# Four residual graph layers with layer norm, adjacency sums and attention

A Trainium2 kernel in raw Bass, and a series of changes to it. Each change is traced through the code, then its result is given.

The kernel keeps `x` in `xs` and runs four residual layers over it; the 320 columns of `small`, `N % 512 == 0` and the step `j == 30` fix `NB` at 32, so `NQ` is 4 and `NG` is 8. In layer 0 the tensor engine transposes `adj` in quarters through banks 0 to 3 of `ps`, the scalar engine copies them to `at16` as scaled F16, and the sync queue stores them in `at_dram` for the later layers. In layers 0, 1 and 3 the aggregations are matmuls of those tiles with values split into `val_hi` and `val_lo`, while the vector engine computes the statistics, the degree sums in `deg` and the residual adds. Layer 2 works in groups of four blocks: `scores` fill banks 4 to 7, `exps` reads them, `attention` builds `p_t`, `p_hi` and `p_lo`, `weighted` accumulates in banks 0 to 3, and `results2` writes the result to `xs`. Each engine has its own queue, written with `steps` or `Fori`, and named semaphores with rising counts order every hand-over.

## The inputs

The reference program's inputs, by name, type and shape:

~~~text
x: float32 [4096, 256]
adj: float32 [4096, 4096]
L0_gnn_W: float32 [256, 256]
L0_gnn_b: float32 [256]
L1_gnn_weight: float32 [256, 256]
L2_gnn_weight: float32 [256, 256]
L2_gnn_bias: float32 [256]
~~~

## The kernel

This version passes the check below.

~~~python
import concourse.bass as bass
from concourse import mybir
from contextlib import ExitStack
P = 128
F32 = mybir.dt.float32
F16 = mybir.dt.float16
I32 = mybir.dt.int32
ALU = mybir.AluOpType
ACT = mybir.ActivationFunctionType
AX = mybir.AxisListType
RMAX = bass.bass_isa.ReduceOp.max
LN_EPS = 1e-5
ATTN_EPS = 1e-8
NORM_EPS = 1e-8
HEAD_EPS = 1e-12
ASC = 2.0 ** 14
VSC = 16.0
EXPONENT_BITS = 0x7F800000
SEMS = """w_loaded b_loaded bias_loaded wmax_part wmax_all p2_clamped p2_masked p2_inv thr_step scaled_w
ident_zero ident_f ident_16 ones_set half_set
deg_zero part_sum at_ready0 acc_done0 y_saved row_saved deg_added
cnt_ready cnt_step deg_step f0_ready cnt1_ready dinv_ready s1_ready r3_clamped r3_ready f3_a f3_b f3_c f3_ready
relu1 epi_done1 acc_done1 x_biased
sumsq_ready ss_clamped inv_ready hn_ready tn_done hnhi_ready hnt_ready s_done exp_done p_done phi_done p_ready
pv_done rden_ready rsc_ready epi_done2 acc_done3 epi_done3 out_stored x1_ready""".split()
PREP_SEMS = "bn_done aggr_done var_ready rstd_ready xn_ready tp_done ht_ready o_done s_ready hi_ready val_ready".split()
def since(eng, sem, count):
    if isinstance(count, int) and count <= 0:
        return
    eng.wait_ge(sem, count)
def steps(eng, n, unroll, lag, body):
    head = -(-(lag + 2) // unroll) * unroll
    for k in range(head):
        body(k, k % unroll, lambda d, k=k: 0 <= k - d < n)
    if n > head:
        with eng.Fori(head, n - unroll + 1, unroll) as k0:
            for u in range(unroll):
                body(k0 + u, u, lambda d: True)
    for k in range(max(n, head), n + lag):
        body(k, k % unroll, lambda d, k=k: 0 <= k - d < n)
def gnn_kernel(nc, x, adj, w0, b0, w1, w2, bias2, out):
    N, D = x.shape
    NB = N // P
    C = D // P
    GB = 4
    NG = NB // GB
    TQ = 8
    NQ = NB // TQ
    assert D == 256 and N % 512 == 0
    x_v = x.rearrange("(t p) d -> p t d", p=P)
    adj_v = adj.rearrange("(t p) j -> t p j", p=P)
    out_v = out.rearrange("(t p) d -> t p d", p=P)
    at_dram = nc.dram_tensor("at_dram", (NB, P, N), F16, kind="Internal").ap()
    with ExitStack() as ctx:
        def sb(name, shape, dt):
            return ctx.enter_context(nc.sbuf_tensor(name, shape, dt))
        sem = {n: ctx.enter_context(nc.semaphore(n)) for n in SEMS}
        prep = [{n: ctx.enter_context(nc.semaphore(f"{n}_{l}")) for n in PREP_SEMS} for l in range(4)]
        x_loaded = [ctx.enter_context(nc.semaphore(f"x_loaded{i}")) for i in range(4)]
        adj_loaded = [ctx.enter_context(nc.semaphore(f"adj_loaded{i}")) for i in range(2)]
        tq_done = ctx.enter_context(nc.semaphore("tq_done"))
        at_stored = [ctx.enter_context(nc.semaphore(f"at_stored{i}")) for i in range(2)]
        a1_loaded = [ctx.enter_context(nc.semaphore(f"a1_loaded{i}")) for i in range(4)]
        a2_loaded = [ctx.enter_context(nc.semaphore(f"a2_loaded{i}")) for i in range(2)]
        a3_loaded = [ctx.enter_context(nc.semaphore(f"a3_loaded{i}")) for i in range(4)]
        xs = sb("xs", [P, NB, D], F32)
        HW = D + 2
        val_hi = [sb(f"val_hi{i}", [P, NB, HW], F16) for i in range(2)]
        val_lo = [sb(f"val_lo{i}", [P, NB, D], F16) for i in range(2)]
        hnt = sb("hnt", [P, 2, C, N], F16)
        y0 = hnt[:, :, :, :].rearrange("p a c n -> p (a c n)").bitcast(F32).rearrange("p (t d) -> p t d", d=D)
        ring = sb("ring", [P, 8 * N], F16)
        stage = [ring[:, i * 2 * N:(i + 1) * 2 * N].bitcast(F32) for i in range(2)]
        at16 = [ring[:, (4 + i) * N:(5 + i) * N] for i in range(2)]
        b0_bc = ring[:, 6 * N:6 * N + 2 * D].bitcast(F32)
        slot1 = [ring[:, i * N:(i + 1) * N] for i in range(4)]
        slot3 = [ring[:, (4 + i) * N:(5 + i) * N] for i in range(4)]
        group = [ring[:, 4 * N:8 * N].rearrange("p (b j i) -> p b j i", b=GB, i=P),
                 ring[:, 0:4 * N].rearrange("p (b j i) -> p b j i", b=GB, i=P)]
        w_all = sb("w_all", [P, 3 * C * D], F32)
        w = w_all[:, :].rearrange("p (l c d) -> p l c d", l=3, c=C)
        e_t = [w_all[:, i * 512:(i + 1) * 512] for i in range(2)]
        p_t = w_all[:, 1024:1536]
        xns = sb("xns", [P, 2 * D], F32)
        xn = [xns[:, i * D:(i + 1) * D] for i in range(2)]
        hs = sb("hs", [P, 4 * D], F32)
        ht = [hs[:, i * D:(i + 1) * D] for i in range(2)]
        s32 = [hs[:, (2 + i) * D:(3 + i) * D] for i in range(2)]
        p_hi = [hs[:, i * 256:(i + 1) * 256].bitcast(F16) for i in range(2)]
        p_lo = [hs[:, (2 + i) * 256:(3 + i) * 256].bitcast(F16) for i in range(2)]
        bias_bc = sb("bias_bc", [P, D], F32)
        ident_f = sb("ident_f", [P, P], F32)
        ident_16 = sb("ident_16", [P, P], F16)
        small = sb("small", [P, 320], F32)
        taken = [0]
        def col(n):
            taken[0] += n
            return small[:, taken[0] - n:taken[0]]
        deg = col(NB)
        part = col(NB)
        row = col(NB)
        f0 = col(NB)
        dinv = col(NB)
        s1 = col(NB)
        f3 = col(NB)
        half = col(NB)
        bn = [col(6) for _ in range(2)]
        mv = [col(2) for _ in range(2)]
        ve = [col(1) for _ in range(2)]
        rstd = [col(1) for _ in range(2)]
        ss = [col(1) for _ in range(2)]
        ssm = [col(1) for _ in range(2)]
        inv = [col(1) for _ in range(2)]
        rden = col(GB)
        rsc = col(GB)
        wpart = col(4)
        wmax = col(4)
        p2 = col(3)
        p2i = col(3)
        thr = col(1)
        carrier = col(1)
        cnt = part
        tmp = deg
        assert taken[0] <= 320
        ps = ctx.enter_context(nc.psum_tensor("ps", [P, 8, 512], F32))
        block = ctx.enter_context(nc.Block())
        @block.sync
        def _(sp):
            for l, wl in enumerate((w0, w1, w2)):
                sp.dma_start(w[:, l, :, :], wl.rearrange("(c p) d -> p c d", p=P)).then_inc(sem["w_loaded"], 16)
            sp.dma_start(b0_bc, b0.partition_broadcast(P)).then_inc(sem["b_loaded"], 16)
            for i in range(4):
                q = NB // 4
                sp.dma_start(xs[:, i * q:(i + 1) * q, :], x_v[:, i * q:(i + 1) * q, :]).then_inc(x_loaded[i], 16)
            sp.dma_start(bias_bc[:, :], bias2.partition_broadcast(P)).then_inc(sem["bias_loaded"], 16)
            def load_and_store(k, u, live):
                if live(0):
                    since(sp, tq_done, (k - 1) * NQ)
                    sp.dma_start(stage[u], adj_v[k, :, :]).then_inc(adj_loaded[u], 16)
                if live(2):
                    sp.wait_ge(sem["at_ready0"], (k - 1) * NQ)
                    sp.dma_start(at_dram[k - 2, :, :], at16[u]).then_inc(at_stored[u], 16)
            steps(sp, NB, 2, 2, load_and_store)
            for i in range(2):
                sp.wait_ge(at_stored[i], NB // 2 * 16)
            sp.wait_ge(sem["acc_done0"], NB)
            sp.wait_ge(sem["deg_added"], NB)
            def load1(k, u, live):
                since(sp, sem["acc_done1"], k - 3)
                sp.dma_start(slot1[u], at_dram[k, :, :]).then_inc(a1_loaded[u], 16)
                if isinstance(k, int) and k == 3:
                    sp.dma_start(group[0], at_dram[0:GB, :, :].rearrange("b p (j i) -> p b j i", i=P)).then_inc(a2_loaded[0], 16)
            steps(sp, NB, 4, 0, load1)
            sp.wait_ge(sem["acc_done1"], NB)
            sp.dma_start(group[1], at_dram[GB:2 * GB, :, :].rearrange("b p (j i) -> p b j i", i=P)).then_inc(a2_loaded[1], 16)
            with sp.Fori(2, NG - 1, 2) as g0:
                for u in range(2):
                    sp.wait_ge(sem["p_done"], (g0 + u - 1) * NB)
                    src = at_dram.rearrange("(g b) p (j i) -> g p b j i", b=GB, i=P)[g0 + u, :, :, :, :]
                    sp.dma_start(group[u], src).then_inc(a2_loaded[u], 16)
            sp.wait_ge(sem["p_done"], (NG - 1) * NB)
            def load3(k, u, live):
                since(sp, sem["acc_done3"], k - 3)
                sp.dma_start(slot3[u], at_dram[k, :, :]).then_inc(a3_loaded[u], 16)
            steps(sp, NB, 4, 0, load3)
        @block.gpsimd
        def _(pool):
            pool.memset(ident_f[:, :], 0.0).then_inc(sem["ident_zero"], 1)
            pool.memset(ident_16[:, :], 0.0).then_inc(sem["ident_zero"], 1)
            pool.memset(half, -0.5).then_inc(sem["half_set"], 1)
            for i in range(2):
                pool.memset(val_hi[i][:, :, D:D + 1], 1.0).then_inc(sem["ones_set"], 1)
            pool.wait_ge(sem["ident_zero"], 2)
            pool.affine_select(out=ident_f[:, :], in_=ident_f[:, :], compare_op=ALU.not_equal, fill=1.0,
                               base=0, pattern=[[-1, P]], channel_multiplier=1).then_inc(sem["ident_f"], 1)
            pool.affine_select(out=ident_16[:, :], in_=ident_16[:, :], compare_op=ALU.not_equal, fill=ASC,
                               base=0, pattern=[[-1, P]], channel_multiplier=1).then_inc(sem["ident_16"], 1)
            pool.wait_ge(sem["wmax_part"], 4)
            pool.partition_all_reduce(wmax, wpart, P, RMAX).then_inc(sem["wmax_all"], 1)
            pool.wait_ge(sem["half_set"], 1)
            def rstds(l):
                def body(k, u, live):
                    pool.wait_ge(prep[l]["var_ready"], k + 1)
                    nc.gpsimd.tensor_tensor(rstd[u], ve[u], half[:, 0:1], ALU.pow).then_inc(prep[l]["rstd_ready"], 1)
                return body
            steps(pool, NB, 2, 0, rstds(0))
            pool.wait_ge(sem["cnt1_ready"], 1)
            nc.gpsimd.tensor_tensor(dinv, dinv, half, ALU.pow).then_inc(sem["dinv_ready"], 1)
            pool.wait_ge(sem["r3_clamped"], 1)
            nc.gpsimd.tensor_tensor(f3, f3, half, ALU.pow).then_inc(sem["r3_ready"], 1)
            steps(pool, NB, 2, 0, rstds(1))
            def powers2(k, u, live):
                rstds(2)(k, u, live)
                pool.wait_ge(sem["ss_clamped"], k + 1)
                nc.gpsimd.tensor_tensor(inv[u], ssm[u], half[:, 0:1], ALU.pow).then_inc(sem["inv_ready"], 1)
            steps(pool, NB, 2, 0, powers2)
            steps(pool, NB, 2, 0, rstds(3))
        def carry_wait():
            nc.vector.memset(carrier, 0.0)
        def stats(dve, l, k, u, scale=1.0):
            s = prep[l]
            carry_wait()
            nc.vector.bn_stats(bn[u], xs[:, k, :]).then_inc(s["bn_done"], 1)
            dve.wait_ge(s["bn_done"], k + 1)
            carry_wait()
            nc.vector.bn_aggr(mv[u], bn[u]).then_inc(s["aggr_done"], 1)
            dve.wait_ge(s["aggr_done"], k + 1)
            nc.vector.tensor_scalar(ve[u], mv[u][:, 1:2], scale, LN_EPS * scale, ALU.mult, ALU.add).then_inc(s["var_ready"], 1)
        def normalize(dve, l, k, u):
            s = prep[l]
            dve.wait_ge(s["rstd_ready"], k + 1)
            if l < 3:
                since(dve, s["tp_done"], k - 1)
            nc.vector.tensor_scalar(xn[u], xs[:, k, :], mv[u][:, 0:1], rstd[u],
                                    ALU.subtract, ALU.mult).then_inc(s["xn_ready"], 1)
        def low_part(dve, l, k, u):
            s = prep[l]
            dve.wait_ge(s["hi_ready"], k + 1)
            nc.vector.tensor_tensor(val_lo[l % 2][:, k, :], s32[u], val_hi[l % 2][:, k, 0:D],
                                    ALU.subtract).then_inc(s["val_ready"], 1)
        @block.vector
        def _(dve):
            nc.vector.memset(deg, 0.0).then_inc(sem["deg_zero"], 1)
            dve.wait_ge(sem["w_loaded"], 48)
            for l in range(3):
                nc.vector.tensor_reduce(wpart[:, l:l + 1], w[:, l, :, :], AX.XY, ALU.max,
                                        apply_absolute_value=True).then_inc(sem["wmax_part"], 1)
            dve.wait_ge(sem["b_loaded"], 16)
            nc.vector.tensor_reduce(wpart[:, 3:4], b0_bc, AX.X, ALU.max,
                                    apply_absolute_value=True).then_inc(sem["wmax_part"], 1)
            dve.wait_ge(sem["wmax_all"], 1)
            nc.vector.tensor_tensor(wmax[:, 0:1], wmax[:, 0:1], wmax[:, 3:4], ALU.max).then_inc(sem["p2_clamped"], 1)
            dve.wait_ge(sem["p2_clamped"], 1)
            nc.vector.tensor_scalar(p2, wmax[:, 0:3], 2.0 ** -60, None, ALU.max).then_inc(sem["p2_clamped"], 1)
            dve.wait_ge(sem["p2_clamped"], 2)
            nc.vector.tensor_scalar(p2.bitcast(I32), p2.bitcast(I32), EXPONENT_BITS, None,
                                    ALU.bitwise_and).then_inc(sem["p2_masked"], 1)
            dve.wait_ge(sem["p2_masked"], 1)
            nc.vector.reciprocal(p2i, p2).then_inc(sem["p2_inv"], 1)
            dve.wait_ge(sem["p2_inv"], 1)
            nc.vector.tensor_scalar(thr, p2i[:, 2:3], NORM_EPS * VSC, None, ALU.mult).then_inc(sem["thr_step"], 1)
            dve.wait_ge(sem["thr_step"], 1)
            nc.vector.tensor_tensor(thr, thr, thr, ALU.mult).then_inc(sem["thr_step"], 1)
            for l in range(3):
                nc.vector.tensor_scalar(w[:, l, :, :], w[:, l, :, :], p2i[:, l:l + 1], VSC,
                                        ALU.mult, ALU.mult).then_inc(sem["scaled_w"], 1)
            nc.vector.tensor_scalar(b0_bc, b0_bc, p2i[:, 0:1], VSC, ALU.mult, ALU.mult).then_inc(sem["scaled_w"], 1)
            dve.wait_ge(sem["scaled_w"], 4)
            for i in range(4):
                dve.wait_ge(x_loaded[i], 16)
            def prep0(k, u, live):
                if live(0):
                    stats(dve, 0, k, u)
                if live(1):
                    normalize(dve, 0, k - 1, 1 - u)
                if live(2):
                    dve.wait_ge(prep[0]["o_done"], k - 1)
                    since(dve, prep[0]["hi_ready"], k - 3)
                    nc.vector.tensor_tensor(s32[u], ps[:, 6 + u, 0:D], b0_bc, ALU.add).then_inc(prep[0]["s_ready"], 1)
                    low_part(dve, 0, k - 2, u)
            steps(dve, NB, 2, 2, prep0)
            dve.wait_ge(sem["deg_zero"], 1)
            def sums0(k, u, live):
                if live(0):
                    since(dve, sem["deg_added"], k)
                    dve.wait_ge(sem["at_ready0"], (k + 1) * NQ)
                    nc.vector.tensor_reduce(part, at16[u].rearrange("p (j i) -> p j i", i=P),
                                            AX.X, ALU.add).then_inc(sem["part_sum"], 1)
                    dve.wait_ge(sem["part_sum"], k + 1)
                    nc.vector.tensor_tensor(deg, deg, part, ALU.add).then_inc(sem["deg_added"], 1)
                if live(1):
                    dve.wait_ge(sem["acc_done0"], k)
                    nc.vector.tensor_copy(y0[:, k - 1, :], ps[:, 5 - u, 0:D])
                    nc.vector.tensor_copy(row[:, bass.ds(k - 1, 1)], ps[:, 5 - u, D:D + 1]).then_inc(sem["y_saved"], 1)
            steps(dve, NB, 2, 1, sums0)
            dve.wait_ge(sem["deg_added"], NB)
            nc.vector.reciprocal(f0, deg).then_inc(sem["f0_ready"], 1)
            dve.wait_ge(sem["y_saved"], NB)
            nc.vector.tensor_scalar(dinv, row, 1.0 / ASC, 1.0, ALU.mult, ALU.add).then_inc(sem["cnt1_ready"], 1)
            nc.vector.tensor_scalar(cnt, row, 1.0 / ASC, None, ALU.mult).then_inc(sem["cnt_ready"], 1)
            dve.wait_ge(sem["cnt_ready"], 1)
            nc.vector.tensor_scalar(f3, cnt, HEAD_EPS ** 2, None, ALU.max).then_inc(sem["r3_clamped"], 1)
            dve.wait_ge(sem["f0_ready"], 1)
            nc.vector.tensor_scalar(f0, f0, p2[:, 0:1], 1.0 / VSC, ALU.mult, ALU.mult).then_inc(sem["f0_ready"], 1)
            dve.wait_ge(sem["dinv_ready"], 1)
            nc.vector.tensor_scalar(s1, dinv, p2[:, 1:2], 1.0 / (ASC * VSC), ALU.mult, ALU.mult).then_inc(sem["s1_ready"], 1)
            dve.wait_ge(sem["r3_ready"], 1)
            nc.vector.tensor_scalar(f3, f3, 1.0, None, ALU.add).then_inc(sem["f3_a"], 1)
            dve.wait_ge(sem["f3_a"], 1)
            nc.vector.tensor_tensor(tmp, cnt, f3, ALU.mult).then_inc(sem["f3_b"], 1)
            dve.wait_ge(sem["f3_b"], 1)
            nc.vector.reciprocal(tmp, tmp).then_inc(sem["f3_c"], 1)
            dve.wait_ge(sem["f3_c"], 1)
            nc.vector.scalar_tensor_tensor(f3, f3, 1.0 / (ASC * VSC), tmp, ALU.mult, ALU.mult).then_inc(sem["f3_ready"], 1)
            dve.wait_ge(sem["f0_ready"], 2)
            dve.wait_ge(sem["s1_ready"], 1)
            dve.wait_ge(sem["f3_ready"], 1)
            def prep1(k, u, live):
                if live(0):
                    nc.vector.scalar_tensor_tensor(xs[:, k, :], y0[:, k, :], f0[:, bass.ds(k, 1)], xs[:, k, :],
                                                   ALU.mult, ALU.add).then_inc(sem["x1_ready"], 1)
                    dve.wait_ge(sem["x1_ready"], k + 1)
                    stats(dve, 1, k, u)
                if live(1):
                    normalize(dve, 1, k - 1, 1 - u)
                if live(2):
                    dve.wait_ge(prep[1]["s_ready"], k - 1)
                    nc.vector.tensor_copy(val_hi[1][:, k - 2, 0:D], s32[u]).then_inc(prep[1]["hi_ready"], 1)
                    low_part(dve, 1, k - 2, u)
            steps(dve, NB, 2, 2, prep1)
            def layer1(k, u, live):
                if live(0):
                    dve.wait_ge(sem["acc_done1"], k + 1)
                    since(dve, sem["hn_ready"], k - 1)
                    nc.vector.tensor_scalar(xn[u], ps[:, u, 0:D], s1[:, bass.ds(k, 1)], 0.0,
                                            ALU.mult, ALU.max).then_inc(sem["relu1"], 1)
                    dve.wait_ge(sem["relu1"], k + 1)
                    nc.vector.tensor_tensor(xs[:, k, :], xs[:, k, :], xn[u], ALU.add).then_inc(sem["epi_done1"], 1)
                    dve.wait_ge(sem["epi_done1"], k + 1)
                    stats(dve, 2, k, u)
                    normalize(dve, 2, k, u)
                    dve.wait_ge(prep[2]["xn_ready"], k + 1)
                    nc.vector.tensor_tensor(xs[:, k, :], xs[:, k, :], bias_bc[:, :], ALU.add).then_inc(sem["x_biased"], 1)
                    dve.wait_ge(prep[2]["s_ready"], k + 1)
                    nc.vector.tensor_copy(val_hi[0][:, k, 0:D], s32[u]).then_inc(prep[2]["hi_ready"], 1)
                    dve.wait_ge(sem["sumsq_ready"], k + 1)
                    nc.vector.tensor_tensor(ssm[u], ss[u], thr, ALU.max).then_inc(sem["ss_clamped"], 1)
                    low_part(dve, 2, k, u)
                    dve.wait_ge(sem["inv_ready"], k + 1)
                    dve.wait_ge(prep[2]["val_ready"], k + 1)
                    nc.vector.tensor_scalar(s32[u], s32[u], inv[u], VSC, ALU.mult, ALU.mult).then_inc(sem["hn_ready"], 1)
                    dve.wait_ge(sem["hnhi_ready"], k + 1)
                    nc.vector.tensor_tensor(hnt[:, 1, :, bass.ds(k * P, P)], ps[:, 5, 0:D].rearrange("p (c i) -> p c i", c=C),
                                            hnt[:, 0, :, bass.ds(k * P, P)], ALU.subtract).then_inc(sem["hnt_ready"], 1)
            dve.wait_ge(sem["bias_loaded"], 16)
            dve.wait_ge(sem["thr_step"], 2)
            steps(dve, NB, 2, 0, layer1)
            def results2(g):
                dve.wait_ge(sem["pv_done"], (g + 1) * NB)
                for b in range(GB):
                    nc.vector.reciprocal(rden[:, b:b + 1], ps[:, b, D:D + 1]).then_inc(sem["rden_ready"], 1)
                dve.wait_ge(sem["rden_ready"], (g + 1) * GB)
                nc.vector.tensor_scalar(rsc, rden, p2[:, 2:3], 1.0 / VSC, ALU.mult, ALU.mult).then_inc(sem["rsc_ready"], 1)
                dve.wait_ge(sem["rsc_ready"], g + 1)
                for b in range(GB):
                    nc.vector.scalar_tensor_tensor(xs[:, g * GB + b, :], ps[:, b, 0:D], rsc[:, b:b + 1],
                                                   xs[:, g * GB + b, :], ALU.mult, ALU.add).then_inc(sem["epi_done2"], 1)
            def prep3(g, b):
                k, u, s = g * GB + b, b % 2, prep[3]
                dve.wait_ge(sem["epi_done2"], k + 1)
                stats(dve, 3, k, u, 1.0 / VSC ** 2)
                normalize(dve, 3, k, u)
                dve.wait_ge(s["xn_ready"], k + 1)
                nc.vector.tensor_scalar(val_hi[1][:, k, 0:D], xn[u], 0.0, None, ALU.max).then_inc(s["hi_ready"], 1)
                dve.wait_ge(s["hi_ready"], k + 1)
                nc.vector.scalar_tensor_tensor(val_lo[1][:, k, :], xn[u], 0.0, val_hi[1][:, k, 0:D],
                                               ALU.max, ALU.subtract).then_inc(s["val_ready"], 1)
            def attention(g, gu, first):
                dve.wait_ge(a2_loaded[gu], g * 8 + 16 - 8 * gu)
                for j in range(NB):
                    n, u = g * NB + j, j % 2
                    since(dve, sem["p_ready"], n)
                    dve.wait_ge(sem["exp_done"], n + 1)
                    nc.vector.scalar_tensor_tensor(p_t.rearrange("p (b i) -> p b i", i=P), group[gu][:, :, j, :],
                                                   ATTN_EPS * ASC, e_t[u].rearrange("p (b i) -> p b i", i=P),
                                                   ALU.add, ALU.mult).then_inc(sem["p_done"], 1)
                    if j >= 2:
                        dve.wait_ge(sem["pv_done"], n - 1)
                    dve.wait_ge(sem["p_done"], n + 1)
                    nc.vector.tensor_copy(p_hi[u], p_t).then_inc(sem["phi_done"], 1)
                    dve.wait_ge(sem["phi_done"], n + 1)
                    nc.vector.tensor_tensor(p_lo[u], p_t, p_hi[u], ALU.subtract).then_inc(sem["p_ready"], 1)
                    if j % 8 == 7 and not first:
                        prep3(g - 1, j // 8)
                results2(g)
            attention(0, 0, True)
            attention(1, 1, False)
            with dve.Fori(2, NG - 1, 2) as g0:
                for gu in range(2):
                    attention(g0 + gu, gu, False)
            for b in range(GB):
                prep3(NG - 1, b)
            def layer3(k, u, live):
                dve.wait_ge(sem["acc_done3"], k + 1)
                nc.vector.scalar_tensor_tensor(xs[:, k, :], ps[:, 4 + u, 0:D], f3[:, bass.ds(k, 1)], xs[:, k, :],
                                               ALU.mult, ALU.add).then_inc(sem["epi_done3"], 1)
            steps(dve, NB, 2, 0, layer3)
        @block.scalar
        def _(act):
            def relu(l, k, u, bank, lag):
                s = prep[l]
                act.wait_ge(s["tp_done"], k + 1)
                since(act, s["o_done"], k - 1)
                nc.scalar.activation(ht[u], ps[:, bank, 0:D], ACT.Relu).then_inc(s["ht_ready"], 1)
            def prep0(k, u, live):
                if live(0):
                    relu(0, k, u, 4 + u, 2)
                if live(1):
                    act.wait_ge(prep[0]["s_ready"], k)
                    nc.scalar.activation(val_hi[0][:, k - 1, 0:D], s32[1 - u], ACT.Copy).then_inc(prep[0]["hi_ready"], 1)
            steps(act, NB, 2, 1, prep0)
            def tiles0(k, u, live):
                for q in range(NQ):
                    act.wait_ge(tq_done, k * NQ + q + 1)
                    if q == 0:
                        since(act, sem["acc_done0"], k - 1)
                        since(act, sem["part_sum"], k - 1)
                        if not (isinstance(k, int) and k < 2):
                            act.wait_ge(at_stored[u], k * 8 - 8 * u)
                    nc.scalar.activation(at16[u][:, q * TQ * P:(q + 1) * TQ * P],
                                         ps[:, 2 * (q % 2):2 * (q % 2) + 2, :], ACT.Copy,
                                         scale=ASC).then_inc(sem["at_ready0"], 1)
            steps(act, NB, 2, 0, tiles0)
            def prep1(k, u, live):
                if live(0):
                    relu(1, k, u, 4 + u, 2)
                if live(1):
                    if isinstance(k, int) and k == 1:
                        act.wait_ge(sem["dinv_ready"], 1)
                    act.wait_ge(prep[1]["o_done"], k)
                    since(act, prep[1]["val_ready"], k - 2)
                    nc.scalar.activation(s32[1 - u], ps[:, 7 - u, 0:D], ACT.Copy,
                                         scale=dinv[:, bass.ds(k - 1, 1)]).then_inc(prep[1]["s_ready"], 1)
            steps(act, NB, 2, 1, prep1)
            def layer1(k, u, live):
                relu(2, k, u, 4, 1)
                act.wait_ge(prep[2]["o_done"], k + 1)
                since(act, sem["tn_done"], k - 1)
                nc.scalar.activation(s32[u], ps[:, 6, 0:D], ACT.Copy).then_inc(prep[2]["s_ready"], 1)
                act.wait_ge(prep[2]["s_ready"], k + 1)
                nc.scalar.activation(ps[:, 6, 0:D], ps[:, 6, 0:D], ACT.Square, accum_out=ss[u]).then_inc(sem["sumsq_ready"], 1)
                act.wait_ge(sem["tn_done"], k + 1)
                nc.scalar.activation(hnt[:, 0, :, bass.ds(k * P, P)], ps[:, 5, 0:D].rearrange("p (c i) -> p c i", c=C),
                                     ACT.Copy).then_inc(sem["hnhi_ready"], 1)
            steps(act, NB, 2, 0, layer1)
            def exps(k, u, live):
                act.wait_ge(sem["s_done"], k + 1)
                since(act, sem["p_done"], k - 1)
                nc.scalar.activation(e_t[u % 2], ps[:, 4 + u, :], ACT.Exp, scale=1.0 / VSC ** 2).then_inc(sem["exp_done"], 1)
            steps(act, NG * NB, 4, 0, exps)
            def store(k, u, live):
                act.wait_ge(sem["epi_done3"], k + 1)
                act.dma_start(out_v[k, :, :], xs[:, k, :]).then_inc(sem["out_stored"], 16)
            steps(act, NB, 2, 0, store)
            act.wait_ge(sem["out_stored"], NB * 16)
        @block.tensor
        def _(pe):
            def transposes(l, k, u, bank, lag):
                s = prep[l]
                pe.wait_ge(s["xn_ready"], k + 1)
                since(pe, s["ht_ready"], k - lag + 1)
                for c in range(C):
                    last = nc.tensor.transpose(ps[:, bank, c * P:(c + 1) * P], xn[u][:, c * P:(c + 1) * P], ident_f[:, :])
                last.then_inc(s["tp_done"], 1)
            def project(l, k, u, bank, free, freed):
                s = prep[l]
                pe.wait_ge(s["ht_ready"], k + 1)
                since(pe, free, freed)
                for c in range(C):
                    last = nc.tensor.matmul(ps[:, bank, 0:D], ht[u][:, c * P:(c + 1) * P], w[:, l, c, :],
                                            start=(c == 0), stop=(c == C - 1))
                last.then_inc(s["o_done"], 1)
            def prepare(l):
                def body(k, u, live):
                    if live(0):
                        transposes(l, k, u, 4 + u, 2)
                    if live(1):
                        project(l, k - 1, 1 - u, 7 - u, prep[l]["s_ready"], k - 2)
                return body
            def block_sum(bank, at, v, j, start, stop):
                nc.tensor.matmul(ps[:, bank, 0:D + 1], at, val_hi[v][:, j, 0:D + 1], start=start, stop=False)
                return nc.tensor.matmul(ps[:, bank, 0:D], at, val_lo[v][:, j, :], start=False, stop=stop)
            pe.wait_ge(sem["ident_f"], 1)
            pe.wait_ge(sem["scaled_w"], 4)
            steps(pe, NB, 2, 1, prepare(0))
            pe.wait_ge(prep[0]["val_ready"], NB)
            pe.wait_ge(sem["ones_set"], 2)
            def layer0(k, u, live):
                for q in range(NQ):
                    if live(0):
                        if q == 0:
                            pe.wait_ge(adj_loaded[u], k * 8 + 16 - 8 * u)
                        since(pe, sem["at_ready0"], k * NQ + q - 1)
                        for r in range(TQ):
                            j = q * TQ + r
                            last = nc.tensor.transpose(ps[:, 2 * (q % 2) + r // 4, (r % 4) * P:(r % 4 + 1) * P],
                                                       stage[u][:, j * P:(j + 1) * P], ident_f[:, :])
                        last.then_inc(tq_done, 1)
                    if live(1):
                        pe.wait_ge(sem["at_ready0"], (k - 1) * NQ + q + 1)
                        if q == 0:
                            since(pe, sem["y_saved"], k - 2)
                        for r in range(TQ):
                            j = q * TQ + r
                            last = block_sum(5 - u, at16[1 - u][:, j * P:(j + 1) * P], 0, j, j == 0, j == NB - 1)
                        if q == NQ - 1:
                            last.then_inc(sem["acc_done0"], 1)
            steps(pe, NB, 2, 1, layer0)
            steps(pe, NB, 2, 1, prepare(1))
            pe.wait_ge(prep[1]["val_ready"], NB)
            pe.wait_ge(sem["ident_16"], 1)
            def transpose_unit(k, u):
                pe.wait_ge(sem["hn_ready"], k + 1)
                since(pe, sem["hnt_ready"], k)
                for c in range(C):
                    last = nc.tensor.transpose(ps[:, 5, c * P:(c + 1) * P], s32[u][:, c * P:(c + 1) * P], ident_f[:, :])
                last.then_inc(sem["tn_done"], 1)
            def layer1(k, u4, live):
                u = u4 % 2
                if live(0):
                    pe.wait_ge(a1_loaded[u4], k * 4 + 16 - 4 * u4)
                    since(pe, sem["epi_done1"], k - 1)
                for j in range(NB):
                    if live(0):
                        block_sum(u, slot1[u4][:, j * P:(j + 1) * P], 1, j, j == 0, False)
                    if live(1):
                        if j == 14:
                            transposes(2, k - 1, 1 - u, 4, 1)
                        if j == 20:
                            project(2, k - 1, 1 - u, 6, sem["sumsq_ready"], k - 1)
                        if j == 30:
                            transpose_unit(k - 1, 1 - u)
                if live(0):
                    block_sum(u, ident_16[:, :], 1, k, False, True).then_inc(sem["acc_done1"], 1)
            steps(pe, NB, 4, 1, layer1)
            pe.wait_ge(sem["hnt_ready"], NB)
            pe.wait_ge(prep[2]["val_ready"], NB)
            def scores(g, j):
                n, bank = g * NB + j, 4 + j % 4
                if j >= 4:
                    pe.wait_ge(sem["exp_done"], n - 3)
                passes = [(0, 0), (0, 1), (1, 0)]
                for c in range(C):
                    for a, b in passes:
                        last = nc.tensor.matmul(ps[:, bank, :], hnt[:, a, c, j * P:(j + 1) * P],
                                                hnt[:, b, c, bass.ds(g * GB * P, GB * P)],
                                                start=(c == 0 and (a, b) == (0, 0)),
                                                stop=(c == C - 1 and (a, b) == (1, 0)))
                last.then_inc(sem["s_done"], 1)
            def weighted(g, j):
                n, u = g * NB + j, j % 2
                pe.wait_ge(sem["p_ready"], n + 1)
                if j == 0:
                    pe.wait_ge(sem["epi_done2"], g * GB)
                for b in range(GB):
                    block_sum(b, p_hi[u][:, b * P:(b + 1) * P], 0, j, j == 0, False)
                    last = nc.tensor.matmul(ps[:, b, 0:D + 1], p_lo[u][:, b * P:(b + 1) * P], val_hi[0][:, j, 0:D + 1],
                                            start=False, stop=(j == NB - 1))
                last.then_inc(sem["pv_done"], 1)
            with pe.Fori(0, NG, 1) as g:
                scores(g, 0)
                scores(g, 1)
                for j in range(NB):
                    if j + 2 < NB:
                        scores(g, j + 2)
                    weighted(g, j)
            pe.wait_ge(prep[3]["val_ready"], NB)
            def layer3(k, u4, live):
                u = u4 % 2
                pe.wait_ge(a3_loaded[u4], k * 4 + 16 - 4 * u4)
                since(pe, sem["epi_done3"], k - 1)
                for j in range(NB):
                    last = block_sum(4 + u, slot3[u4][:, j * P:(j + 1) * P], 1, j, j == 0, j == NB - 1)
                last.then_inc(sem["acc_done3"], 1)
            steps(pe, NB, 4, 0, layer3)
_INS = ['x', 'adj', 'L0_gnn_W', 'L0_gnn_b', 'L1_gnn_weight', 'L2_gnn_weight', 'L2_gnn_bias']
def kernel(**inputs):
    import numpy as _np
    import concourse.bacc as _bacc
    from concourse import mybir as _mybir
    from concourse.bass_utils import run_bass_kernel_spmd as _run
    nc = _bacc.Bacc("TRN2", target_bir_lowering=False, num_devices=1)
    arrays, args = {}, []
    for name in _INS:
        a = _np.ascontiguousarray(inputs[name])
        arrays[f"in_{name}"] = a
        args.append(nc.dram_tensor(f"in_{name}", a.shape, _mybir.dt.from_np(a.dtype), kind="ExternalInput").ap())
    out = nc.dram_tensor("out", inputs["x"].shape, _mybir.dt.float32, kind="ExternalOutput").ap()
    gnn_kernel(nc, *args, out)
    r = _run(nc, [arrays], core_ids=[0])
    return r.results[0]["out"]
~~~

## The check

Each version is built for the chip and then run in the instruction-level simulator with its race detector on. The run must end, and the outputs must be finite and agree with the reference within bounds. A version can fail by a data race (a PSUM bank conflict among them), a semaphore race, a deadlock, NaN or inf, wrong values, a read of memory that it has not written, or a refusal by the build. The simulator fills memory that was never written with NaN and refuses most reads of bytes that still belong to an earlier tile.

## Change 1, to the kernel above

~~~diff
--- before.py
+++ after.py
@@ -195,14 +195,14 @@
                 nc.gpsimd.tensor_tensor(inv[u], ssm[u], half[:, 0:1], ALU.pow).then_inc(sem["inv_ready"], 1)
             steps(pool, NB, 2, 0, powers2)
             steps(pool, NB, 2, 0, rstds(3))
-        def carry_wait():
-            nc.vector.memset(carrier, 0.0)
+        def part_wait(dve):
+            dve.wait_ge(sem["deg_zero"], 1)
         def stats(dve, l, k, u, scale=1.0):
             s = prep[l]
-            carry_wait()
+            part_wait(dve)
             nc.vector.bn_stats(bn[u], xs[:, k, :]).then_inc(s["bn_done"], 1)
             dve.wait_ge(s["bn_done"], k + 1)
-            carry_wait()
+            part_wait(dve)
             nc.vector.bn_aggr(mv[u], bn[u]).then_inc(s["aggr_done"], 1)
             dve.wait_ge(s["aggr_done"], k + 1)
             nc.vector.tensor_scalar(ve[u], mv[u][:, 1:2], scale, LN_EPS * scale, ALU.mult, ALU.add).then_inc(s["var_ready"], 1)
~~~

The change replaces the `carrier` memset before `bn_stats` and `bn_aggr` in `stats` with a wait on `deg_zero`. Two things are to be checked: whether `bn_stats` and `bn_aggr` each start only after the writes to `xs` and `bn[u]` that they read have completed, and whether `deg_zero` has a pending or completed increment at every `part_wait`, so that none can block.

Every call of `stats` has its own wait for `xs[:, k, :]` ahead of it. Layer 0 passes four waits on `x_loaded[i]` at 16 before its loop. The other layers wait for `x1_ready`, `epi_done1` and `epi_done2` at k + 1, each raised by the instruction that wrote the block. These waits are separate lines on the vector queue, so they hold `bn_stats` back without the memset, whose only output was `carrier`, a column nothing reads.

`bn_aggr` reads `bn[u]` behind `dve.wait_ge(s["bn_done"], k + 1)`, and `bn_stats` raises `bn_done` once per k. `bn[u]` is rewritten two blocks later, when the wait on `aggr_done` at k + 1 has long been passed. Both reads stay ordered by completion counts.

`deg_zero` is raised by `nc.vector.memset(deg, 0.0).then_inc(sem["deg_zero"], 1)`, the first instruction of the vector block, with no wait in front of it. Each `part_wait` comes later on that same queue and asks for 1, and no line lowers the count. The one increment satisfies all 256 waits of four layers, 32 blocks and two calls.

Verdict: it passes the check.

Result: the version passed the check.

## Change 2, to the kernel above

~~~diff
--- before.py
+++ after.py
@@ -262,11 +262,11 @@
             dve.wait_ge(sem["deg_zero"], 1)
             def sums0(k, u, live):
                 if live(0):
-                    since(dve, sem["deg_added"], k)
                     dve.wait_ge(sem["at_ready0"], (k + 1) * NQ)
                     nc.vector.tensor_reduce(part, at16[u].rearrange("p (j i) -> p j i", i=P),
                                             AX.X, ALU.add).then_inc(sem["part_sum"], 1)
                     dve.wait_ge(sem["part_sum"], k + 1)
+                    since(dve, sem["deg_added"], k)
                     nc.vector.tensor_tensor(deg, deg, part, ALU.add).then_inc(sem["deg_added"], 1)
                 if live(1):
                     dve.wait_ge(sem["acc_done0"], k)
@@ -359,7 +359,6 @@
                 dve.wait_ge(a2_loaded[gu], g * 8 + 16 - 8 * gu)
                 for j in range(NB):
                     n, u = g * NB + j, j % 2
-                    since(dve, sem["p_ready"], n)
                     dve.wait_ge(sem["exp_done"], n + 1)
                     nc.vector.scalar_tensor_tensor(p_t.rearrange("p (b i) -> p b i", i=P), group[gu][:, :, j, :],
                                                    ATTN_EPS * ASC, e_t[u].rearrange("p (b i) -> p b i", i=P),
~~~

The change moves the `deg_added` wait in `sums0` from before the reduce to before the add, and removes the `p_ready` wait at the head of each `attention` step. Two things are to be checked: whether the add into `deg` has read `part` before the next reduce overwrites it, and whether the subtraction into `p_lo` has read `p_t` before the next step overwrites it.

The add of block k - 1 reads `part`, and the reduce of block k writes it. Between them the vector queue now holds a wait on `acc_done0`, the copies to `y0` and `row`, and the wait on `at_ready0` at 4(k + 1). At `k = 1` even the copies are absent, since `live(1)` was false at `k = 0`. The scalar copies behind `at_ready0` at 8 wait on `tq_done`, and `since` drops their waits with count 0. Nothing there depends on the first add, and `deg_added` at 1 is asked only after the second reduce. That reduce races with the add's read of `part`.

`p_t` is also a single buffer. The subtraction of step n - 1 reads it and raises `p_ready` to n, while step n, past the first of its group, now asks only for `exp_done` at n + 1 before it overwrites `p_t`. At `n = 1` the score and exponential need no result of step 0's subtraction, and `phi_done` at 1 covers only the copy into `p_hi`. This is a second race of the same kind. `sums0` stands far ahead of `attention` on the vector queue, so the race on `part` is met first, at its second trip.

Verdict: it fails with a data race.

Result: the version failed with a data race.

~~~text
RaceCondition: Single-core race (core 0)
WRITE(small) without proper synchronization with prior op READ(small) which is DVE instruction #273, but this WRITE is only synchronized with DVE instructions through #272.
Prior Instruction I-527 : DVE TensorTensor wait:S[part_sum]>=1 out=[dt.float32@small_set:[[320, 128], [1, 32]]] in=[dt.float32@small_set:[[320, 128], [1, 32]], dt.float32@small_set+32:[[320, 128], [1, 32]]] op=AluOpType.add  update:S[deg_added]++1
Current Instruction I-529 : DVE TensorReduce wait:S[at_ready0]>=8 out=[dt.float32@small_set+32:[[320, 128], [1, 32]]] in=[dt.float16@ring_set+20480:[[32768, 128], [128, 32], [1, 128]]] op=AluOpType.add axis=AxisListType.X  update:S[part_sum]++1
~~~

## Change 3, to the kernel above

~~~diff
--- before.py
+++ after.py
@@ -373,6 +373,7 @@
                     if j % 8 == 7 and not first:
                         prep3(g - 1, j // 8)
                 results2(g)
+            dve.sem_inc(sem["epi_done2"], 1)
             attention(0, 0, True)
             attention(1, 1, False)
             with dve.Fori(2, NG - 1, 2) as g0:
@@ -408,7 +409,7 @@
                         if not (isinstance(k, int) and k < 2):
                             act.wait_ge(at_stored[u], k * 8 - 8 * u)
                     nc.scalar.activation(at16[u][:, q * TQ * P:(q + 1) * TQ * P],
-                                         ps[:, 2 * (q % 2):2 * (q % 2) + 2, :], ACT.Copy,
+                                         ps[:, q % 4, :].bitcast(F16), ACT.Copy,
                                          scale=ASC).then_inc(sem["at_ready0"], 1)
             steps(act, NB, 2, 0, tiles0)
             def prep1(k, u, live):
~~~

The change adds one DVE increment of `epi_done2` before the first `attention`, and makes `tiles0` read one bank of `ps` as F16 in place of two banks as F32. Two things are to be checked: whether `prep3` and `weighted` still wait for every `results2` write they depend on, and whether `tiles0` reads the banks and dtype that the `layer0` transposes wrote for quarter q.

`dve.sem_inc(sem["epi_done2"], 1)` puts the count one ahead of the `results2` writes, while `prep3` still asks k + 1 and `weighted` still asks `g * GB`. `prep3(7, 0)` directly follows `results2(7)` and asks for 29, which 1 + 28 from groups 0 to 6 already gives. Its `bn_stats` reads `xs[:, 28, :]` with no wait covering that block's write. This is a fault, but it lies at the end of layer 2, and layer 0 comes first.

The `layer0` transposes write quarter q as F32 into banks `2 * (q % 2) + r // 4`: 0 and 1 for even q, 2 and 3 for odd q. `tiles0` now reads bank q as F16 halves, so at `q = 1` it reads bank 1, which holds part of quarter 0.

Before quarter 2 of block 0 the tensor engine waits for `at_ready0` at 1, raised by the copy of quarter 0 alone. From `r = 4` it writes bank 1, while the copy of quarter 1 may still be reading it. The Trainium skill's page "PSUM — Partial Sum Buffer" forbids two engines on one bank and quadrant at once.

Verdict: it fails with a data race.

Result: the version failed with a data race.

~~~text
PsumBankConflict: PSUM bank conflict (core 0): PE WRITE(ps) and the earlier Activation READ(ps) both use PSUM bank 1, partitions 0-31, and nothing orders them: the earlier instruction is Activation instruction #66 and engine PE is only synchronized with Activation instructions through #65. Two engines may not access one 2048-byte PSUM bank within the same 32-partition quadrant at the same time, reads included and whether or not their bytes overlap (here partitions 0-127 on Activation and 0-127 on PE): the bank is one single-ported RAM per partition and the hardware does not arbitrate. On trn2 the NEFF runs to completion and NRT reports TRAINIUM_NC_ERROR_TYPE_PSUM_COLLISION (NRT_EXEC_COMPLETED_WITH_ERR, code 1004), a colliding read can return corrupted data and a colliding Activation or DVE write is mostly dropped; measured for every pairing of a PE write, an Activation read or write and a DVE read or write in one block, clean across quadrants and across banks. Order the two with a semaphore wait, or put them on different banks. (neuron-cc's scheduler fences such pairs, in a pass concourse does not run; Tile serializes the accesses to each PSUM bank.)
[cut]
~~~
